# A change to a kernel

A Trainium2 kernel in raw Bass. Each change is traced through the code before it is run; then its result is given, and at the end why.

## The inputs

From the reference program:

~~~python
kernel_name = 'mk_prb_d1_jaxref_r8_3470d4'
~~~

The reference program's inputs, by name, type and shape:

~~~text
L0_attn_inputs: float32 [4, 1024, 128]
L0_attn_Wq: float32 [128, 128]
L0_attn_bq: float32 [128]
L0_attn_Wk: float32 [128, 128]
L0_attn_bk: float32 [128]
L0_attn_Wv: float32 [128, 128]
L0_attn_bv: float32 [128]
L0_attn_Wo: float32 [128, 128]
L0_attn_bo: float32 [128]
L0_ffn_w_gate: float32 [352, 128]
L0_ffn_w_up: float32 [352, 128]
L0_ffn_w_down: float32 [128, 352]
~~~

## The kernel

This version passes the check below. Parts that the changes do not touch are left out, as marked.

~~~python
from contextlib import ExitStack
import concourse.bass as bass
from concourse import mybir
F32 = mybir.dt.float32
BF16 = mybir.dt.bfloat16
I32 = mybir.dt.int32
ALU = mybir.AluOpType
ACT = mybir.ActivationFunctionType
AX = mybir.AxisListType
P = 128
B, S, E = 4, 1024, 128
H = 16
D = E // H
I = 352
NT = B * S // P
GT = 4
NG = B * S // (GT * P)
GW = GT * P
QUADS = H // 4
KT = S // P
HALF = S // 2
UNITS = 2 * KT
NU = B * QUADS * UNITS
BLK = 16
IC = [(0, 128), (128, 128), (256, I - 256)]
LN_EPS = 1e-5
LN_TILES = [slice(0, KT), slice(KT, NT)]
SCALE = float(D) ** -0.5
# ... lines 29 to 40 left out
assert len(K_PART) == C and ROW_END <= XROWS
W_GATE, W_UP, W_DOWN = 0, 3 * P, 6 * P
W_END = 6 * P + I
PW = 2 * P
JOB_0 = W_END + PW
PI = 2 * I
NP = NT // 2
QKV_IN = 16 * 6
W_IN = 16 * 7
X_LOADS = 4
PARTS_IN = 16 * 6
GATHERED = 16 * 4
BIAS_IN = 16 * 2
MAX_IN = 16 * 2
# ... lines 55 to 64 stand in the diff
    m, c = divmod(pos, 16)
    n, half = divmod(m, 2)
    x, g, qt = c % 2, c // 8, c // 2 % 4
    return m, n // QUADS, n % QUADS, half, x, g, qt
def unit_of(U):
# ... lines 70 to 96 stand in the diff
        act[key] = len(act)
    def to_dve(*key):
        dve[key] = len(dve)
    for g in range(2):
        for name in ("xnT", "q", "k", "v"):
            to_act(name, g)
    for pos in range(LEAD):
# ... lines 104 to 110 stand in the diff
            for j in (2 * i, 2 * i + 1):
# ... lines 112 to 120 stand in the diff
    with ExitStack() as ctx:
        def sb(name, shape, dt):
            return ctx.enter_context(nc.sbuf_tensor(name, shape, dt))
        def psum(name, shape, dt):
            return ctx.enter_context(nc.psum_tensor(name, shape, dt))
# ... lines 126 to 133 left out
        wq_s, wk_s, wv_s, wo_s = (sb(n, [P, P], F32) for n in ("wq_s", "wk_s", "wv_s", "wo_s"))
# ... lines 135 to 139 left out
        gT_s = sb("gT_s", [P, I], F32)
        uT_s = sb("uT_s", [P, I], F32)
        dT_s = sb("dT_s", [P, 3 * P], F32)
        x_s = sb("x_s", [P, NT * P], F32)
# ... lines 144 to 153 left out
        q_rows = nc.dram_tensor("q_rows", [P, C, B * S], BF16, kind="Internal").ap()
        k_rows = nc.dram_tensor("k_rows", [P, C, B * S], BF16, kind="Internal").ap()
# ... lines 156 to 167 left out
        ctxT_s = sb("ctxT_s", [P, GW], F32)
        o_s = [sb(f"o_s{i}", [P, GW], F32) for i in range(2)]
        xq = sb("xq", [P, PW], F32)
        xqT = sb("xqT", [P, PW], F32)
        tanh_s = sb("tanh_s", [P, PI], F32)
        gate_s = sb("gate_s", [P, PI], F32)
        hid = sb("hid", [P, PI], F32)
        hq = sb("hq", [P, 2, 3 * P], F32)
        hqT = [sb(f"hqT{i}", [P, 3 * P], F32) for i in range(2)]
# ... lines 177 to 195 left out
        bias_in = [sem(f"bias_in{i}") for i in range(QUADS)]
# ... lines 197 to 204 left out
        gathered = [sem(f"gathered{i}") for i in range(QUADS)]
# ... lines 206 to 209 left out
        st_free = sem("st_free")
        mx_full = sem("mx_full")
        mx_free = sem("mx_free")
# ... lines 213 to 231 left out
        def bank(*key):
            i = ST[key] % 3
            return low[:, 512 * i:512 * i + 512]
        def slot(*key):
            return mx[MX[key] % 2]
# ... lines 237 to 243 left out
        def _(sp):
            for i in range(2):
                sp.sem_inc(stored[i], 16)
# ... lines 247 to 254 left out
            for dst, src in ((wq_s, wq), (wk_s, wk), (wv_s, wv)):
                sp.dma_start(dst[:], src).then_inc(qkv_in, 16)
            for dst, src in ((bq_s, bq), (bk_s, bk), (bv_s, bv)):
                sp.dma_start(dst[:], src.rearrange("(p a) -> p a", a=1)).then_inc(qkv_in, 16)
            for g in range(2, NG):
                x_load(g)
            for base, w in ((W_GATE, wg), (W_UP, wu)):
                sp.dma_start(w_all[:, base:base + 2 * P].rearrange("p (c k) -> p c k", k=P),
                             w[0:2 * P, :].rearrange("(c p) k -> p c k", p=P)).then_inc(w_in, 16)
                sp.dma_start(w_all[0:IC[2][1], base + 2 * P:base + 3 * P], w[2 * P:I, :]).then_inc(w_in, 16)
            sp.dma_start(w_all[:, W_DOWN:W_DOWN + I], wd).then_inc(w_in, 16)
            sp.dma_start(wo_s[:], wo).then_inc(w_in, 16)
            sp.dma_start(bo_s[:], bo.rearrange("(a e) -> a e", a=1).to_broadcast([P, E])).then_inc(w_in, 16)
            def part_rows(part):
                return slice(*((0, 3), (3, 5), (5, 6))[part])
            def q_part(g, part):
                to = q_rows[:, part_rows(part), g * GW:(g + 1) * GW]
                sp.dma_start(to, qk_p[g % 2][0][:, part:part + 1, :].to_broadcast([P, to.shape[1], GW])).then_inc(
                    parts_out[g % 2], 16)
            def k_parts(g, part):
                to = k_rows[:, part_rows(part), g * GW:(g + 1) * GW]
                sp.dma_start(to, qk_p[g % 2][1][:, 0:to.shape[1], :]).then_inc(parts_out[g % 2], 16)
            def parts_to_dram(g):
                sp.wait_ge(two_parts_ok, g + 1)
# ... lines 279 to 282 left out
                sp.wait_ge(parts_ok, g + 1)
                q_part(g, 2)
                k_parts(g, 0)
            def gather(b, quad):
                r0, col = 32 * quad * C, b * S
                if b:
                    sp.wait_ge(st_free, ST["exp", ((b - 1) * QUADS + quad + 1) * UNITS - 1, 3] + 1)
                for i in range(2):
                    sp.wait_ge(parts_out[i], (b + 1) * PARTS_IN)
                for to, rows in ((q_op, q_flat), (k_op, k_flat)):
                    for x in range(2):
                        sp.dma_start(to[quad][XROWS * x:XROWS * x + HROWS, :, :],
                                     rows[r0:r0 + 4 * HROWS, col:col + S].rearrange(
                                         "(g x r) s -> x r g s", g=2, x=2)[x]).then_inc(gathered[quad], 16)
            def bias_rows_in(quad):
                for x in range(2):
                    sp.dma_start(k_op[quad][XROWS * x + ROW_BIAS:XROWS * x + ROW_MAX, :, :],
                                 bias_rows[4 * quad:4 * quad + 4].rearrange("(g x) c s -> x c g s", x=2)[x]).then_inc(
                                     bias_in[quad], 16)
            def max_rows(m):
                i, quad, half = m % 2, m // 2 % QUADS, m % 2
                sp.wait_ge(st_free, ST["turn", m] + 1)
                if m >= 2:
                    sp.wait_ge(m_in[i], m // 2 * MAX_IN)
                sp.dma_start(m_rows[i].rearrange("c x g t q -> (c x g t) q"), max_t[i][:]).then_inc(m_out[i], 16)
                sp.wait_ge(m_out[i], (m // 2 + 1) * 16)
                for part in range(2):
                    sp.dma_start(q_op[quad][ROW_MAX + part:P:XROWS, :, half * HALF:(half + 1) * HALF],
# ... lines 311 to 317 stand in the diff
            sp.dma_start(bias_rows, bias_p).then_inc(bias_out, 16)
            sp.wait_ge(ones_ok, 1)
            sp.wait_ge(bias_out, 16)
            for quad in range(QUADS):
                bias_rows_in(quad)
            for g in range(2):
                parts_to_dram(g)
# ... lines 325 to 343 stand in the diff
        @block.gpsimd
        def _(pool):
            steps = [0]
            def mark(ins):
                steps[0] += 1
                ins.then_inc(pool_step, 1)
            def settle():
                pool.wait_ge(pool_step, steps[0])
            def link(ins):
                mark(ins)
                settle()
            link(nc.gpsimd.memset(ident[:], 0.0))
            nc.gpsimd.affine_select(out=ident[:], in_=ident[:], compare_op=ALU.not_equal, fill=1.0, base=0,
                                    pattern=[[-1, P]], channel_multiplier=1).then_inc(ident_ok, 1)
            link(nc.gpsimd.memset(slope[:], 0.0))
            for h in range(H):
                link(nc.gpsimd.affine_select(out=slope[:], in_=slope[:], compare_op=ALU.not_equal, fill=SLOPES[h],
# ... lines 361 to 381 left out
            nc.gpsimd.tensor_scalar(bv_w[:], ident[:], 0.0, bv_s[:, 0:1], ALU.mult, ALU.add).then_inc(bv_ok, 1)
            def scale_to_grid(job):
                pool.wait_ge(inv_ok, job + 1)
                if job == 0:
                    n = W_END // BLK
                    mark(nc.gpsimd.tensor_tensor(blocks(zb[:, 0:W_END]), blocks(w_all[:]), spread(inv[:, 0:n]), ALU.mult))
                    mark(nc.gpsimd.tensor_tensor(blocks(zb[:, W_END:JOB_0]), blocks(pair_x(0)),
                                                 spread(inv[:, n:n + PW // BLK]), ALU.mult))
                else:
                    n = PI // BLK
                    mark(nc.gpsimd.tensor_tensor(blocks(zb[:, 0:PI]), blocks(hid[:]), spread(inv[:, 0:n]), ALU.mult))
                    if job < NP:
                        mark(nc.gpsimd.tensor_tensor(blocks(zb[:, PI:PI + PW]), blocks(pair_x(job)),
                                                     spread(inv[:, n:n + PW // BLK]), ALU.mult))
                settle()
                pool.sem_inc(z_ok, 1)
            def round_on_grid(job):
                w = job_cols(job)
                z, m = zb[:, 0:w], mb[:, 0:w]
                pool.wait_ge(pow_ok, job + 1)
                link(nc.gpsimd.tensor_scalar(m, m, 1.0, ROUND, ALU.max, ALU.mult))
                link(nc.gpsimd.tensor_tensor(z, z, m, ALU.add))
                link(nc.gpsimd.tensor_tensor(z, z, m, ALU.subtract))
                n = PI // BLK
                if job == 0:
                    n = W_END // BLK
                    mark(nc.gpsimd.tensor_tensor(blocks(w_all[:]), blocks(z[:, 0:W_END]), spread(sc[:, 0:n]), ALU.mult))
                    link(nc.gpsimd.tensor_tensor(blocks(xq[:]), blocks(z[:, W_END:JOB_0]),
                                                 spread(sc[:, n:n + PW // BLK]), ALU.mult))
                else:
                    if job >= 2:
                        pool.wait_ge(st_full, ST["hT", job - 2, 1] + 1)
                    mark(nc.gpsimd.tensor_tensor(
                        hq[:, :, 0:I].rearrange("p t (n k) -> p t n k", k=BLK),
                        z[:, 0:PI].rearrange("p (t n k) -> p t n k", t=2, k=BLK),
                        sc[:, 0:n].rearrange("p (t n) -> p t n", t=2).unsqueeze(3).to_broadcast([P, 2, n // 2, BLK]),
                        ALU.mult))
                    if job < NP:
                        pool.wait_ge(st_full, ST["xT", job - 1] + 1)
                        mark(nc.gpsimd.tensor_tensor(blocks(xq[:]), blocks(z[:, PI:PI + PW]),
                                                     spread(sc[:, n:n + PW // BLK]), ALU.mult))
                    settle()
                pool.sem_inc(quant_ok, 1)
            def add_bias(b):
                pool.wait_ge(bo_ok, 1)
                for i in range(2):
                    group = x_s[:, b * S + i * GW:b * S + (i + 1) * GW].rearrange("p (t e) -> p t e", e=E)
                    ins = nc.gpsimd.tensor_tensor(group, group, bo_s[:].unsqueeze(1).to_broadcast([P, GT, E]), ALU.add)
# ... lines 430 to 439 left out
            def three_parts(g, j, name):
                i = g % 2
                f, r, p = qk_f[i][j][:], qk_r[i][j][:], qk_p[i][j]
                pool.wait_ge(st_free, ST[name, g] + 1)
                if j == 0:
                    pool.wait_ge(parts_out[i], g // 2 * PARTS_IN)
                link(nc.gpsimd.tensor_copy(p[:, 0, :], f))
                link(nc.gpsimd.tensor_tensor(r, f, p[:, 0, :], ALU.subtract))
                link(nc.gpsimd.tensor_copy(p[:, 1, :], r))
                link(nc.gpsimd.tensor_tensor(p[:, 2, :], r, p[:, 1, :], ALU.subtract))
# ... lines 450 to 452 left out
            def swish(p):
                pool.wait_ge(st_free, ST["gate", p, 1] + 1)
                link(nc.gpsimd.tensor_scalar(tanh_s[:], tanh_s[:], 1.0, None, ALU.add))
                nc.gpsimd.tensor_tensor(gate_s[:], tanh_s[:], gate_s[:], ALU.mult).then_inc(swish_ok, 1)
            scale_to_grid(0)
            round_on_grid(0)
            link(nc.gpsimd.memset(v_op[1][:], 0.0))
            nc.gpsimd.memset(v_op[1][:, :, :, D:D + 1], 1.0).then_inc(v_zero_ok, 1)
            for U in range(NU):
# ... lines 462 to 481 stand in the diff
                act.wait_ge(var_ok, part + 1)
                ln_part = ln[:, :, LN_TILES[part]]
                nc.scalar.activation(ln_part[:, 1, :], ln_part[:, 0, :], ACT.Sqrt).then_inc(std_ok, 1)
            def full(*key):
                act.wait_ge(st_full, ST[key] + 1)
            def normalize(g):
                for t in range(GT):
                    ins = nc.scalar.activation(xn_s[0][:, (g * GT + t) * P:(g * GT + t + 1) * P],
                                               x_s[:, (g * GT + t) * P:(g * GT + t + 1) * P], ACT.Identity,
                                               scale=rstd[:, g * GT + t:g * GT + t + 1],
                                               bias=nmr[:, g * GT + t:g * GT + t + 1])
                ins.then_inc(xn_ok, 1)
            def keep_xnT(g):
                full("xnT", g)
                if g >= 2:
                    act.wait_ge(st_full, ST["v", g - 2] + 1)
                nc.scalar.copy(xnT_s[g % 2][:], bank("xnT", g)).then_inc(st_free, 1)
            def keep_q(g):
                full("q", g)
                if g >= 2:
                    act.wait_ge(parts_ok, g - 1)
                if g < 2:
                    nc.scalar.activation(qk_p[g][0][:, 0, :], bank("q", g), ACT.Identity, bias=bqs_s[:, 0:1], scale=SCALE)
                nc.scalar.activation(qk_f[g % 2][0][:], bank("q", g), ACT.Identity, bias=bqs_s[:, 0:1],
                                     scale=SCALE).then_inc(st_free, 1)
            def keep_k(g):
                full("k", g)
                if g < 2:
                    nc.scalar.activation(qk_p[g][1][:, 0, :], bank("k", g), ACT.Identity, bias=bk_s[:, 0:1])
                nc.scalar.activation(qk_f[g % 2][1][:], bank("k", g), ACT.Identity, bias=bk_s[:, 0:1]).then_inc(st_free, 1)
            def keep_v(g):
                b, i = g // 2, g % 2
                full("v", g)
                act.wait_ge(v_zero_ok, min(b, 1) + 1)
                if b >= 2:
                    act.wait_ge(pv_done, (b - 1) * QUADS * UNITS)
                nc.scalar.copy(v_op[b % 2][:, i * GT:(i + 1) * GT, :, 0:D].rearrange("p t h d -> p (t h) d"),
                               bank("v", g).rearrange("p (c d) -> p c d", d=D)).then_inc(st_free, 1)
            def exponential(U, j):
                if U < NU:
                    x, g = HEAD[j]
                    full("exp", U, j)
                    nc.scalar.activation(probs[U % 3][:, 2 * g + x, :], bank("exp", U, j), ACT.Exp).then_inc(st_free, 1)
            def keep_turn(m):
                full("turn", m)
# ... lines 527 to 532 stand in the diff
            act.wait_ge(bqs_ok, 1)
            act.wait_ge(ln_ok, 1)
            normalize(0)
            keep_xnT(0)
            normalize(1)
            keep_q(0)
            keep_k(0)
            keep_v(0)
            keep_xnT(1)
            keep_q(1)
            keep_k(1)
            keep_v(1)
# ... lines 545 to 551 stand in the diff
                    exponential(U, j)
                    if j == 0 and U % KT == 1 and U > KT:
                        m = U // KT - 1
                        act.wait_ge(pv_done, U - 1)
# ... lines 556 to 603 stand in the diff
            def mark(ins):
                count[0] += 1
                ins.then_inc(dve_step, 1)
            def settle():
                dve.wait_ge(dve_step, count[0])
            def link(ins):
                mark(ins)
                settle()
            def full(*key):
                dve.wait_ge(mx_full, MX[key] + 1)
            def norm_stats(part):
                tiles = LN_TILES[part]
                for load in range(tiles.start * X_LOADS // NT, tiles.stop * X_LOADS // NT):
                    dve.wait_ge(x_in[load], 16 * NG // X_LOADS)
                    for t in range(load * NT // X_LOADS, (load + 1) * NT // X_LOADS):
                        mark(nc.vector.bn_stats(stats[:, t, :], x_s[:, t * P:(t + 1) * P]))
# ... lines 620 to 623 left out
                nc.vector.tensor_scalar(ln[:, 0, tiles], mv[:, tiles, 1], LN_EPS, None, ALU.add).then_inc(var_ok, 1)
            def norm_scale(part):
# ... lines 626 to 635 left out
                nc.vector.tensor_scalar(nmr[:, tiles], w1, -1.0, None, ALU.mult).then_inc(ln_ok, 1)
# ... lines 637 to 643 left out
            def two_parts(g):
                for j, name in ((0, "q"), (1, "k")):
                    dve.wait_ge(st_free, ST[name, g] + 1)
# ... lines 647 to 649 left out
            def block_maxima(job):
                if job == 0:
                    dve.wait_ge(w_in, W_IN)
                    dve.wait_ge(pad_ok, 2)
                    n = W_END // BLK
                    mark(nc.vector.tensor_reduce(am[:, 0:n], blocks(w_all[:]), AX.X, ALU.max, apply_absolute_value=True))
                    dve.wait_ge(xn_ok, 1)
                    mark(nc.vector.tensor_reduce(am[:, n:n + PW // BLK], blocks(pair_x(0)), AX.X, ALU.max,
                                                 apply_absolute_value=True))
                else:
                    n = PI // BLK
                    mark(nc.vector.tensor_reduce(am[:, 0:n], blocks(hid[:]), AX.X, ALU.max, apply_absolute_value=True))
                    if job < NP:
                        dve.wait_ge(xn_ok, job // 4 * 2 + job % 4 // 2 + 1)
                        mark(nc.vector.tensor_reduce(am[:, n:n + PW // BLK], blocks(pair_x(job)), AX.X, ALU.max,
                                                     apply_absolute_value=True))
# ... lines 666 to 682 left out
            def reduce_chunk(pos):
                m, b, quad, half, x, g, qt = chunk(pos)
                to = neg_max[m % 2][:, 8 * x + 4 * g + qt:8 * x + 4 * g + qt + 1]
                full("max", pos)
                nc.vector.tensor_reduce(to, slot("max", pos)[:], AX.X, ALU.max, negate=True).then_inc(mx_free, 1)
                if pos % 16 == 15:
                    dve.wait_ge(mx_free, MX["max", pos] + 1)
                    if m >= 2:
                        dve.wait_ge(st_full, ST["turn", m - 2] + 1)
                    link(nc.vector.tensor_copy(neg_parts[m % 2][:, 0:16], neg_max[m % 2][:]))
                    nc.vector.tensor_tensor(neg_parts[m % 2][:, 16:32], neg_max[m % 2][:], neg_parts[m % 2][:, 0:16],
                                            ALU.subtract).then_inc(parts_max_ok, 1)
# ... lines 695 to 712 stand in the diff
                    heads = slot("pvT", p)[:, 0:512].rearrange("p (t h c) -> p t h c", h=4, c=32)
                    if b >= 2 and quad == 0 and half == 0:
                        dve.wait_ge(st_full, ST["ctxT", 2 * b - 3] + 1)
                    link(nc.vector.reciprocal(pv_r[:].rearrange("p (t h) -> p t h", h=4), heads[:, :, :, D]))
                    nc.vector.tensor_tensor(
                        ctx_s[b % 2][:, 4 * half:4 * half + 4, 32 * quad:32 * quad + 32].rearrange(
                            "p t (h d) -> p t h d", d=D), heads[:, :, :, 0:D],
# ... lines 720 to 730 stand in the diff
                    dve.sem_inc(mx_free, 1)
                    dve.sem_inc(bo_ok, 1)
            mark(nc.vector.memset(v_op[0][:], 0.0))
            norm_stats(0)
            norm_scale(0)
            settle()
# ... lines 737 to 743 left out
            norm_scale(1)
            block_maxima(0)
            block_scales(0)
            block_inverses(0)
            for pos in range(LEAD):
# ... lines 749 to 755 stand in the diff
                        job_on_vector(job)
# ... lines 757 to 768 stand in the diff
                if ST[key] >= 3:
                    pe.wait_ge(st_free, ST[key] - 2)
            def free_slot(*key):
                if MX[key] >= 2:
                    pe.wait_ge(mx_free, MX[key] - 1)
            def project(name, g):
                i = g % 2
                free_bank(name, g)
                if name == "xnT":
                    pe.wait_ge(xn_ok, g + 1)
                    for t in range(GT):
                        c = (i * GT + t) * P
                        ins = nc.tensor.transpose(bank("xnT", g)[:, t * P:(t + 1) * P], xn_s[g // 2 % 2][:, c:c + P], ident[:])
                    ins.then_inc(st_full, 1)
                    return
                pe.wait_ge(st_free, ST["xnT", g] + 1)
# ... lines 785 to 792 left out
            def half_chunk(pos, kh):
                m, b, quad, half, x, g, qt = chunk(pos)
# ... lines 795 to 797 left out
                if pos % 32 == 0 and kh == 0:
                    pe.wait_ge(bias_in[quad], BIAS_IN)
                    pe.wait_ge(gathered[quad], (b + 1) * GATHERED)
# ... lines 801 to 803 left out
                if kh == 1:
                    ins.then_inc(mx_full, 1)
            def turn(m):
# ... lines 807 to 809 left out
                nc.tensor.transpose(bank("turn", m)[0:32, 0:64].bitcast(BF16), neg_parts[m % 2][:],
                                    ident_b[:]).then_inc(st_full, 1)
            def score(U, j):
                b, quad, half, kt = unit_of(U)
# ... lines 814 to 819 left out
                nc.tensor.matmul(bank("exp", U, j), k_op[quad][r, g, kt * P:(kt + 1) * P],
                                 q_op[quad][r, g, half * HALF:(half + 1) * HALF], start=True, stop=True).then_inc(st_full, 1)
            def value_product(U):
                b, quad, half, kt = unit_of(U)
                if kt == 0 and U:
                    pe.wait_ge(pv_kept, U // KT)
                if U % (QUADS * UNITS) == 0:
                    pe.wait_ge(st_free, ST["v", 2 * b + 1] + 1)
                pe.wait_ge(st_free, ST["exp", U, 3] + 1)
                for hh in range(4):
                    ins = nc.tensor.matmul(pv[32 * hh:32 * hh + 32, :], v_op[b % 2][:, kt, 4 * quad + hh, :],
                                           probs[U % 3][:, hh, :], start=(kt == 0), stop=(kt == KT - 1),
                                           tile_position=(0, 32 * hh))
                ins.then_inc(pv_done, 1)
            def job_on_array(job):
                kind, p = job[0], job[1] if len(job) > 1 else 0
                if kind == "xT":
                    free_bank("xT", p)
                    pe.wait_ge(quant_ok, p + 1)
                    for t in range(2):
                        ins = nc.tensor.transpose(bank("xT", p)[:, t * P:(t + 1) * P], xq[:, t * P:(t + 1) * P], ident[:])
                    ins.then_inc(st_full, 1)
                elif kind == "gate":
                    t = job[2]
                    free_bank("gate", p, t)
                    pe.wait_ge(st_free, max(ST["xT", p], ST["gT",]) + 1)
# ... lines 846 to 857 stand in the diff
                    pe.wait_ge(quant_ok, p + 2)
                    for c in range(3):
                        ins = nc.tensor.transpose(bank("hT", p, t)[:, c * P:(c + 1) * P], hq[:, t, c * P:(c + 1) * P],
# ... lines 861 to 872 stand in the diff
                elif kind == "turn":
                    turn(p)
                elif kind == "pvT":
                    free_slot("pvT", p)
                    pe.wait_ge(pv_kept, p + 1)
                    for t in range(4):
                        ins = nc.tensor.transpose(slot("pvT", p)[:, t * P:(t + 1) * P], pv_s[:, t * P:(t + 1) * P], ident[:])
                    ins.then_inc(mx_full, 1)
                elif kind == "ctxT":
                    free_bank("ctxT", p)
                    pe.wait_ge(mx_free, MX["pvT", p // 2 * 8 + 6 + p % 2] + 1)
                    for t in range(4):
                        ins = nc.tensor.transpose(bank("ctxT", p)[:, t * P:(t + 1) * P],
# ... lines 886 to 895 stand in the diff
                    free_slot("bvo")
                    pe.wait_ge(bv_ok, 1)
                    pe.wait_ge(w_in, W_IN)
                    nc.tensor.matmul(slot("bvo")[:, 0:P], bv_w[:], wo_s[:], start=True, stop=True).then_inc(mx_full, 1)
                elif kind in ("gT", "uT"):
                    free_bank(kind)
                    pe.wait_ge(quant_ok, 1)
                    base = W_GATE if kind == "gT" else W_UP
                    for c, (i0, n) in enumerate(IC):
                        ins = nc.tensor.transpose(bank(kind)[:, i0:i0 + n], w_all[0:n, base + c * P:base + (c + 1) * P],
                                                  ident[0:n, 0:n])
                    ins.then_inc(st_full, 1)
                elif kind == "dT":
                    free_bank("dT")
                    pe.wait_ge(quant_ok, 1)
                    for c, (i0, n) in enumerate(IC):
                        ins = nc.tensor.transpose(bank("dT")[0:n, c * P:(c + 1) * P],
# ... lines 913 to 915 left out
            project("xnT", 0)
# ... lines 917 to 920 left out
            for name in ("xnT", "q", "k", "v"):
                project(name, 1)
            for pos in range(LEAD):
                for kh in range(2):
# ... lines 925 to 931 stand in the diff
                        if pos < CHUNKS:
# ... lines 933 to 939 stand in the diff
                for job in end(U):
                    job_on_array(job)
_INS = ["L0_attn_inputs", "L0_attn_Wq", "L0_attn_bq", "L0_attn_Wk", "L0_attn_bk", "L0_attn_Wv", "L0_attn_bv",
        "L0_attn_Wo", "L0_attn_bo", "L0_ffn_w_gate", "L0_ffn_w_up", "L0_ffn_w_down"]
_OUTS = [((B, S, E), "float32")]
def kernel(**inputs):
# ... lines 946 to 951 left out
    for name in _INS:
        a = _np.ascontiguousarray(inputs[name])
        arrays[f"in_{name}_dram"] = a
        args.append(nc.dram_tensor(f"in_{name}_dram", a.shape, _mybir.dt.from_np(a.dtype), kind="ExternalInput").ap())
    for i, (shape, dtype) in enumerate(_OUTS):
        dt = _mybir.dt.from_np(_np.dtype(dtype))
        args.append(nc.dram_tensor(f"out_{i}_dram", shape, dt, kind="ExternalOutput").ap())
# ... lines 959 to 961 left out
~~~

## The check

Each version is built for the chip and then run in the instruction-level simulator with its race detector on. The run must end, and the outputs must be finite and agree with the reference within bounds. A version can fail by a data race, a semaphore race, a deadlock, NaN or inf, wrong values, a read of memory that it has not written, or a refusal by the build. The simulator fills memory that was never written with NaN and refuses most reads of bytes that still belong to an earlier tile.

## Change 1, to the kernel above

~~~diff
--- before.py
+++ after.py
@@ -55,10 +55,9 @@
 LEAD = 23
 CHUNKS = 2 * B * QUADS * UNITS
 HALVES = 2 * B * QUADS
-def ffn_unit(p):
-    return 10 + 15 * p
-def group_unit(g):
-    return 19 + 60 * (g // 2 - 1) + 15 * (g % 2)
+FFN_FIRST, FFN_STEP = 4, 15
+MIDDLE = ("gate", "q", "k", "v", "gT", "uT", "dT", "bvo")
+IN_DVE_RING = ("up", "down", "pvT", "wo", "bvo")
 def turn_unit(m):
     return (16 * m + 15 - LEAD) // 2 + 1
 def chunk(pos):
@@ -70,27 +69,55 @@
     n, u = divmod(U, UNITS)
     return n // QUADS, n % QUADS, u // KT, u % KT
 HEAD = ((1, 0), (1, 1), (0, 0), (0, 1))
-def extras(U):
-    out = []
-    p, f = divmod(U - ffn_unit(0), ffn_unit(1) - ffn_unit(0))
-    if 0 <= p < NP:
-        out += {0: [("xT", p)], 1: [("gate", p, 0)], 2: [("gate", p, 1)], 5: [("up", p)], 12: [("hT", p, 0)],
-                13: [("hT", p, 1)], 14: [("down", p)]}.get(f, [])
-    for g in range(2, NG):
-        out += {0: [("xnT", g)], 1: [("q", g)], 2: [("k", g)], 9: [("v", g)]}.get(U - group_unit(g), [])
-    out += [("turn", m) for m in range(LEAD // 16, HALVES) if turn_unit(m) == U]
-    m, f = U // KT - 1, U % KT
-    if m >= 0:
-        out += [("pvT", m)] * (f == 2)
+def norm_unit(b):
+    return 1 if b == 1 else 60 * b - 59
+def parts_unit(g):
+    return 60 * (g // 2 - 1) + 16 + 15 * (g % 2)
+def plan():
+    at, busy = {}, set()
+    def put(first, *job):
+        place = job[0] in MIDDLE
+        while (first, place) in busy:
+            first += 1
+        busy.add((first, place))
+        at[job] = first
+        return first
+    for U, job in enumerate(("bvo", "gT", "uT", "dT")):
+        put(U, job)
+    for m in range(HALVES):
+        if turn_unit(m) >= 0:
+            put(turn_unit(m), "turn", m)
+        U = put(KT * (m + 1) + 2, "pvT", m)
         if m // 2 % QUADS == QUADS - 1:
-            out += {4: [("ctxT", m // 8 * 2 + m % 2)], 5: [("wo", m // 8 * 2 + m % 2)]}.get(f, [])
-    out += {0: [("bvo",)], 7: [("gT",)], 8: [("uT",)], 9: [("dT",)]}.get(U, [])
-    return out
-IN_DVE_RING = ("up", "down", "pvT", "wo", "bvo")
+            hb = m // 8 * 2 + m % 2
+            U = put(U + 1, "ctxT", hb)
+            for i in range(2):
+                U = put(U + 1, "wo", hb, i)
+    for b in range(1, B):
+        for g in (2 * b, 2 * b + 1):
+            U = norm_unit(b) + 1 + 8 * (g % 2)
+            for name in ("xnT", "q", "k", "v"):
+                U = put(U + 1, name, g)
+            assert at["k", g] < parts_unit(g), at
+    for p in range(NP):
+        U = put(FFN_FIRST + FFN_STEP * p, "xT", p)
+        U = put(U + 1, "gate", p, 0)
+        U = put(U + 1, "gate", p, 1)
+        U = put(U + 2, "up", p, 0)
+        U = put(U + 1, "up", p, 1)
+        U = put(U + 7, "hT", p, 0)
+        U = put(U + 1, "hT", p, 1)
+        U = put(U + 1, "down", p, 0)
+        U = put(U + 1, "down", p, 1)
+    return at
+AT = plan()
+JOBS = {}
+for _job, _unit in AT.items():
+    JOBS.setdefault(_unit, []).append(_job)
 def middle(U):
-    return [job for job in extras(U) if job[0] in IN_DVE_RING]
+    return [job for job in JOBS.get(U, ()) if job[0] in MIDDLE]
 def end(U):
-    return [job for job in extras(U) if job[0] not in IN_DVE_RING]
+    return [job for job in JOBS.get(U, ()) if job[0] not in MIDDLE]
 def rings():
     act, dve = {}, {}
     def to_act(*key):
@@ -104,7 +131,9 @@
         to_dve("max", pos)
         if pos == 17:
             to_act("turn", 0)
-    for U in range(NU + KT):
+    def to_ring(job):
+        (to_dve if job[0] in IN_DVE_RING else to_act)(*job)
+    for U in range(NU + 2 * KT):
         for i in range(2):
             if LEAD + 2 * U + i < CHUNKS:
                 to_dve("max", LEAD + 2 * U + i)
@@ -112,9 +141,9 @@
                 if U < NU:
                     to_act("exp", U, j)
             for job in middle(U) if i == 0 else ():
-                to_dve(*job)
+                to_ring(job)
         for job in end(U):
-            to_act(*job)
+            to_ring(job)
     return act, dve
 ST, MX = rings()
 def attn_ffn(nc, x, wq, bq, wk, bk, wv, bv, wo, bo, wg, wu, wd, out):
@@ -311,7 +340,7 @@
                                  m_rows[i][part].rearrange("x g t q -> x g (t q)")).then_inc(m_in[i], 16)
             def store(hb):
                 g, i = hb, hb % 2
-                sp.wait_ge(mx_free, MX["wo", hb] + 1)
+                sp.wait_ge(mx_free, MX["wo", hb, 1] + 1)
                 sp.dma_start(out_tok[g * GT:(g + 1) * GT].rearrange("t p e -> p t e"),
                              o_s[i].rearrange("p (t e) -> p t e", e=E)).then_inc(stored[i], 16)
             sp.wait_ge(bias_ok, 1)
@@ -325,19 +354,19 @@
             for quad in range(QUADS):
                 gather(0, quad)
             max_rows(0)
-            for U in range(NU + KT):
-                for m in range(LEAD // 16, HALVES):
-                    if turn_unit(m) + 1 == U:
-                        max_rows(m)
+            for U in range(NU + 2 * KT):
+                for job in end(U - 1):
+                    if job[0] == "turn":
+                        max_rows(job[1])
                 for g in range(2, NG):
-                    if group_unit(g) + 8 == U:
+                    if parts_unit(g) + 4 == U:
                         parts_to_dram(g)
                 for b in range(1, B):
                     for quad in range(QUADS):
-                        if max(group_unit(2 * b + 1) + 9, (b - 1) * QUADS * UNITS + (quad + 1) * UNITS + 1) == U:
+                        if max(parts_unit(2 * b + 1) + 5, (b - 1) * QUADS * UNITS + (quad + 1) * UNITS + 1) == U:
                             gather(b, quad)
-                for job in extras(U - 1):
-                    if job[0] == "wo":
+                for job in end(U - 1):
+                    if job[0] == "wo" and job[2] == 1:
                         store(job[1])
             for i in range(2):
                 sp.wait_ge(stored[i], 16 + 16 * NG // 2)
@@ -462,20 +491,19 @@
                 b, u = divmod(U, QUADS * UNITS)
                 if u == 2:
                     add_bias(b)
+                for p in range(NP):
+                    if U == AT["gate", p, 1] + 1:
+                        swish(p)
+                    if U == AT["up", p, 1] + 1:
+                        scale_to_grid(p + 1)
+                    if U == AT["up", p, 1] + 3:
+                        round_on_grid(p + 1)
                 for g in range(2, NG):
-                    if U == group_unit(g) - 2:
+                    if U == norm_unit(g // 2):
                         normalize(g)
-                    if U == group_unit(g) + 4:
+                    if U == parts_unit(g):
                         three_parts(g, 0, "q")
-                    if U == group_unit(g) + 4:
                         three_parts(g, 1, "k")
-                for p in range(NP):
-                    if U == ffn_unit(p) + 3:
-                        swish(p)
-                    if U == ffn_unit(p) + 6:
-                        scale_to_grid(p + 1)
-                    if U == ffn_unit(p) + 8:
-                        round_on_grid(p + 1)
         @block.scalar
         def _(act):
             def std(part):
@@ -527,6 +555,48 @@
                 if m >= 2:
                     act.wait_ge(m_out[m % 2], m // 2 * 16)
                 nc.scalar.copy(max_t[m % 2][:], bank("turn", m)[0:32, 0:64].bitcast(BF16)).then_inc(st_free, 1)
+            def job_on_scalar(job):
+                kind, p = job[0], job[1] if len(job) > 1 else 0
+                if kind == "xT":
+                    full("xT", p)
+                    if p:
+                        act.wait_ge(mx_full, MX["up", p - 1, 1] + 1)
+                    nc.scalar.copy(xqT[:], bank("xT", p)[:, 0:PW]).then_inc(st_free, 1)
+                elif kind == "gate":
+                    t = job[2]
+                    full("gate", p, t)
+                    if p:
+                        act.wait_ge(mx_free, MX["up", p - 1, 1] + 1)
+                    nc.scalar.activation(tanh_s[:, t * I:(t + 1) * I], bank("gate", p, t)[:, 0:I], ACT.Tanh, scale=0.5)
+                    nc.scalar.copy(gate_s[:, t * I:(t + 1) * I], bank("gate", p, t)[:, 0:I]).then_inc(st_free, 1)
+                elif kind == "hT":
+                    t = job[2]
+                    full("hT", p, t)
+                    if p:
+                        act.wait_ge(mx_full, MX["down", p - 1, t] + 1)
+                    nc.scalar.copy(hqT[t][:], bank("hT", p, t)[:, 0:3 * P]).then_inc(st_free, 1)
+                elif kind == "xnT":
+                    keep_xnT(p)
+                elif kind == "q":
+                    keep_q(p)
+                elif kind == "k":
+                    keep_k(p)
+                elif kind == "v":
+                    keep_v(p)
+                elif kind == "turn":
+                    keep_turn(p)
+                elif kind == "ctxT":
+                    full("ctxT", p)
+                    if p:
+                        act.wait_ge(mx_full, MX["wo", p - 1, 1] + 1)
+                    nc.scalar.copy(ctxT_s[:], bank("ctxT", p)).then_inc(st_free, 1)
+                elif kind in ("gT", "uT"):
+                    full(kind)
+                    nc.scalar.copy((gT_s if kind == "gT" else uT_s)[:], bank(kind)[:, 0:I]).then_inc(st_free, 1)
+                elif kind == "dT":
+                    full("dT")
+                    nc.scalar.copy(dT_s[:, 0:2 * P], bank("dT")[:, 0:2 * P])
+                    nc.scalar.copy(dT_s[0:96, 2 * P:3 * P], bank("dT")[0:96, 2 * P:3 * P]).then_inc(st_free, 1)
             std(0)
             act.wait_ge(qkv_in, QKV_IN)
             nc.scalar.mul(bqs_s[:], bq_s[:], SCALE).then_inc(bqs_ok, 1)
@@ -545,7 +615,7 @@
             std(1)
             nc.scalar.activation(exp_warm[:], bqs_s[:], ACT.Exp)
             keep_turn(0)
-            for U in range(NU + KT):
+            for U in range(NU + 2 * KT):
                 if 3 <= U < NU:
                     act.wait_ge(pv_done, U - 2)
                 for j in range(4):
@@ -556,48 +626,10 @@
                         if m:
                             act.wait_ge(mx_full, MX["pvT", m - 1] + 1)
                         nc.scalar.copy(pv_s[:], pv).then_inc(pv_kept, 1)
+                    for job in middle(U) if j == 1 else ():
+                        job_on_scalar(job)
                 for job in end(U):
-                    kind, p = job[0], job[1] if len(job) > 1 else 0
-                    if kind == "xT":
-                        full("xT", p)
-                        if p:
-                            act.wait_ge(mx_full, MX["up", p - 1] + 1)
-                        nc.scalar.copy(xqT[:], bank("xT", p)[:, 0:PW]).then_inc(st_free, 1)
-                    elif kind == "gate":
-                        t = job[2]
-                        full("gate", p, t)
-                        if p:
-                            act.wait_ge(mx_free, MX["up", p - 1] + 1)
-                        nc.scalar.activation(tanh_s[:, t * I:(t + 1) * I], bank("gate", p, t)[:, 0:I], ACT.Tanh, scale=0.5)
-                        nc.scalar.copy(gate_s[:, t * I:(t + 1) * I], bank("gate", p, t)[:, 0:I]).then_inc(st_free, 1)
-                    elif kind == "hT":
-                        t = job[2]
-                        full("hT", p, t)
-                        if p:
-                            act.wait_ge(mx_full, MX["down", p - 1] + 1)
-                        nc.scalar.copy(hqT[t][:], bank("hT", p, t)[:, 0:3 * P]).then_inc(st_free, 1)
-                    elif kind == "xnT":
-                        keep_xnT(p)
-                    elif kind == "q":
-                        keep_q(p)
-                    elif kind == "k":
-                        keep_k(p)
-                    elif kind == "v":
-                        keep_v(p)
-                    elif kind == "turn":
-                        keep_turn(p)
-                    elif kind == "ctxT":
-                        full("ctxT", p)
-                        if p:
-                            act.wait_ge(mx_full, MX["wo", p - 1] + 1)
-                        nc.scalar.copy(ctxT_s[:], bank("ctxT", p)).then_inc(st_free, 1)
-                    elif kind in ("gT", "uT"):
-                        full(kind)
-                        nc.scalar.copy((gT_s if kind == "gT" else uT_s)[:], bank(kind)[:, 0:I]).then_inc(st_free, 1)
-                    elif kind == "dT":
-                        full("dT")
-                        nc.scalar.copy(dT_s[:, 0:2 * P], bank("dT")[:, 0:2 * P])
-                        nc.scalar.copy(dT_s[0:96, 2 * P:3 * P], bank("dT")[0:96, 2 * P:3 * P]).then_inc(st_free, 1)
+                    job_on_scalar(job)
         @block.vector
         def _(dve):
             count = [0]
@@ -695,18 +727,21 @@
             def job_on_vector(job):
                 kind, p = job[0], job[1] if len(job) > 1 else 0
                 if kind == "up":
-                    full("up", p)
+                    t = job[2]
+                    full("up", p, t)
                     dve.wait_ge(swish_ok, p + 1)
                     dve.wait_ge(z_ok, p + 1)
-                    link(nc.vector.scalar_tensor_tensor(
-                        hid.rearrange("p (t c) -> p t c", c=I), gate_s.rearrange("p (t c) -> p t c", c=I), 0.5,
-                        slot("up", p)[:].rearrange("p (t c) -> p t c", c=512)[:, :, 0:I], ALU.mult, ALU.mult))
+                    half = slice(t * I, (t + 1) * I)
+                    mark(nc.vector.scalar_tensor_tensor(hid[:, half], gate_s[:, half], 0.5, slot("up", p, t)[:, 0:I],
+                                                        ALU.mult, ALU.mult))
+                    settle()
                     dve.sem_inc(mx_free, 1)
                 elif kind == "down":
-                    full("down", p)
+                    t = job[2]
+                    full("down", p, t)
                     dve.wait_ge(xb_ok, p // 4 + 1)
-                    to = x_s[:, p * PW:(p + 1) * PW]
-                    nc.vector.tensor_tensor(to, slot("down", p)[:, 0:PW], to, ALU.add).then_inc(mx_free, 1)
+                    to = x_s[:, p * PW + t * P:p * PW + (t + 1) * P]
+                    nc.vector.tensor_tensor(to, slot("down", p, t)[:, 0:P], to, ALU.add).then_inc(mx_free, 1)
                 elif kind == "pvT":
                     b, quad, half = p // 8, p // 2 % QUADS, p % 2
                     full("pvT", p)
@@ -720,11 +755,12 @@
                         pv_r[:].rearrange("p (t h) -> p t h", h=4).unsqueeze(3).to_broadcast([P, 4, 4, D]),
                         ALU.mult).then_inc(mx_free, 1)
                 elif kind == "wo":
-                    full("wo", p)
+                    i = job[2]
+                    full("wo", p, i)
                     dve.wait_ge(stored[p % 2], (p // 2 + 1) * 16)
-                    dve.wait_ge(mx_free, MX["down", 2 * p + 1] + 1)
-                    nc.vector.tensor_tensor(o_s[p % 2][:], slot("wo", p)[:, 0:512], x_s[:, p * GW:(p + 1) * GW],
-                                            ALU.add).then_inc(mx_free, 1)
+                    dve.wait_ge(mx_free, MX["down", 2 * p + 1, 1] + 1)
+                    nc.vector.tensor_tensor(o_s[p % 2][:, i * PW:(i + 1) * PW], slot("wo", p, i)[:, 0:PW],
+                                            x_s[:, p * GW + i * PW:p * GW + (i + 1) * PW], ALU.add).then_inc(mx_free, 1)
                 elif kind == "bvo":
                     full("bvo")
                     link(nc.vector.tensor_tensor(bo_s[:], slot("bvo")[:, 0:P], bo_s[:], ALU.add))
@@ -749,7 +785,7 @@
                 if pos == 8:
                     powers(0)
                 reduce_chunk(pos)
-            for U in range(NU + KT):
+            for U in range(NU + 2 * KT):
                 for i in range(2):
                     pos = LEAD + 2 * U + i
                     for job in middle(U) if i == 1 else ():
@@ -757,12 +793,14 @@
                     if pos < CHUNKS:
                         reduce_chunk(pos)
                     for p in range(NP):
-                        if U == ffn_unit(p) + 5 and i == 1:
-                            block_maxima(p + 1)
-                        if U == ffn_unit(p) + 6:
+                        if U == AT["up", p, 1] + 1:
                             (block_scales if i == 0 else block_inverses)(p + 1)
-                        if U == ffn_unit(p) + 8 and i == 0:
+                        if U == AT["up", p, 1] + 3 and i == 0:
                             powers(p + 1)
+                for job in end(U):
+                    job_on_vector(job)
+                    if job[0] == "up" and job[2] == 1:
+                        block_maxima(job[1] + 1)
         @block.tensor
         def _(pe):
             def free_bank(*key):
@@ -846,12 +884,11 @@
                     nc.tensor.matmul(bank("gate", p, t)[:, 0:I], xqT[:, t * P:(t + 1) * P], gT_s[:],
                                      start=True, stop=True).then_inc(st_full, 1)
                 elif kind == "up":
-                    free_slot("up", p)
+                    t = job[2]
+                    free_slot("up", p, t)
                     pe.wait_ge(st_free, max(ST["xT", p], ST["uT",]) + 1)
-                    for t in range(2):
-                        ins = nc.tensor.matmul(slot("up", p)[:, 512 * t:512 * t + I], xqT[:, t * P:(t + 1) * P], uT_s[:],
-                                               start=True, stop=True)
-                    ins.then_inc(mx_full, 1)
+                    nc.tensor.matmul(slot("up", p, t)[:, 0:I], xqT[:, t * P:(t + 1) * P], uT_s[:],
+                                     start=True, stop=True).then_inc(mx_full, 1)
                 elif kind == "hT":
                     t = job[2]
                     free_bank("hT", p, t)
@@ -861,12 +898,12 @@
                                                   ident[:])
                     ins.then_inc(st_full, 1)
                 elif kind == "down":
-                    free_slot("down", p)
-                    pe.wait_ge(st_free, max(ST["hT", p, 1], ST["dT",]) + 1)
-                    for t in range(2):
-                        for c, (_, n) in enumerate(IC):
-                            ins = nc.tensor.matmul(slot("down", p)[:, t * P:(t + 1) * P], hqT[t][0:n, c * P:(c + 1) * P],
-                                                   dT_s[0:n, c * P:(c + 1) * P], start=(c == 0), stop=(c == 2))
+                    t = job[2]
+                    free_slot("down", p, t)
+                    pe.wait_ge(st_free, max(ST["hT", p, t], ST["dT",]) + 1)
+                    for c, (_, n) in enumerate(IC):
+                        ins = nc.tensor.matmul(slot("down", p, t)[:, 0:P], hqT[t][0:n, c * P:(c + 1) * P],
+                                               dT_s[0:n, c * P:(c + 1) * P], start=(c == 0), stop=(c == 2))
                     ins.then_inc(mx_full, 1)
                 elif kind in ("xnT", "q", "k", "v"):
                     project(kind, p)
@@ -886,10 +923,12 @@
                                                   ctx_s[p // 2 % 2][:, 4 * (p % 2) + t, :], ident[:])
                     ins.then_inc(st_full, 1)
                 elif kind == "wo":
-                    free_slot("wo", p)
+                    i = job[2]
+                    free_slot("wo", p, i)
                     pe.wait_ge(st_free, ST["ctxT", p] + 1)
-                    for t in range(4):
-                        ins = nc.tensor.matmul(slot("wo", p)[:, t * P:(t + 1) * P], ctxT_s[:, t * P:(t + 1) * P], wo_s[:],
+                    for t in range(2):
+                        c = (2 * i + t) * P
+                        ins = nc.tensor.matmul(slot("wo", p, i)[:, t * P:(t + 1) * P], ctxT_s[:, c:c + P], wo_s[:],
                                                start=True, stop=True)
                     ins.then_inc(mx_full, 1)
                 elif kind == "bvo":
@@ -925,7 +964,7 @@
                     half_chunk(pos, kh)
                 if pos == 17:
                     turn(0)
-            for U in range(NU + KT):
+            for U in range(NU + 2 * KT):
                 for i in range(2):
                     pos = LEAD + 2 * U + i
                     for kh in range(2):
@@ -933,7 +972,7 @@
                             half_chunk(pos, kh)
                         if U < NU:
                             score(U, 2 * i + kh)
-                    if 0 < U <= NU and i == (0 if middle(U) else 1):
+                    if 0 < U <= NU and i == 1:
                         value_product(U - 1)
                     for job in middle(U) if i == 0 else ():
                         job_on_array(job)
~~~

### Trace

1. Hunks in diff order.
- Constants: `ffn_unit` and `group_unit` go; `FFN_FIRST, FFN_STEP = 4, 15` and `MIDDLE` arrive; `IN_DVE_RING` only moves up.
- `plan()` assigns each job a unit, one job per (unit, place); `middle` and `end` read `JOBS`.
- `rings()` fills `ST`/`MX` through `to_ring`, over `NU + 2 * KT` = 272 units.
- SP: `store` waits for `MX["wo", hb, 1]`; `max_rows`, `parts_to_dram` and `gather` move.
- Pool: `swish`, `scale_to_grid`, `round_on_grid` are keyed on `AT`; `three_parts` on `parts_unit`.
- ACT: `job_on_scalar`, called after j == 1 for middle jobs and at the unit's end. Buffers: `xqT`, `tanh_s`, `gate_s`, `hqT`, `ctxT_s`.
- DVE: `up`, `down`, `wo` split in two; end jobs run after both chunks; `block_maxima` follows the second `up`.
- PE: the same splits in the `mx` slots; `value_product` always at i == 1.

2. Do ring order and issue order agree? `rings()` places a unit's chunk 0, exp 0 and 1, middle jobs, chunk 1, exp 2 and 3, end jobs. PE issues middle jobs after i = 0's scores and end jobs last. ACT runs middle jobs after `exponential(U, 1)`. DVE runs middle jobs at i = 1 before `reduce_chunk`, then end jobs. Kinds that an engine does not own fall through its if/elif chain. The orders agree for `st_free`/`st_full` and `mx_free`/`mx_full`.

3. Does the later `value_product` block ACT? For U = 17, ACT's copy of `pv` waits `pv_done` ≥ 16; `value_product(15)` is issued in unit 16. PE's `value_product(16)` in unit 17 waits `pv_kept` ≥ 2, given by that copy at j = 0. For exp, `pv_done` ≥ U − 2 needs `value_product(U-3)`, issued in unit U − 2. No cycle here.

4. Are the split buffers guarded? `hqT[t]` waits for `MX["down", p - 1, t]`, the only down matmuls that read that half. `xqT` waits for `up, p-1, 1`, after both gate matmuls in PE order; the TensorE page of the Trainium skill says matmuls complete in program order. `tanh_s`/`gate_s` wait for `mx_free` of `up, p-1, 1`. In `up`, each half of `hid` waits `z_ok` ≥ p + 1, so the previous grid scaling has read `hid`; `settle()` precedes `dve.sem_inc(mx_free, 1)` and `block_maxima`. The bounds are 352 columns in a slot, `(i+1)*PW` = 512 for `o_s`. These close.

5. The waits now depend on the units that `plan()` finds. DVE's wo has `dve.wait_ge(mx_free, MX["down", 2 * p + 1, 1] + 1)`. Every visible increment of `mx_free` comes from DVE, in ring order. Question: does `down(2hb+1, 1)` always come before `wo(hb, 0)`? No assert in `plan()` tests this, so the units are worked out by hand.

6. Fixed end jobs. `turn_unit(m)` = 8m − 3: 5, 13, 21, 29, 37, 45, 53. `pvT` m sits at 8m + 10: 10, 18, 26, 34, 42, 50. For m = 6 (hb 0): pvT 58, ctxT 59, wo 60 and 61. For m = 7 (hb 1): pvT 66, ctxT 67, wo 68 and 69. Turn 8 wants 61, gets 62; pvT 8 takes 74; turn 9 wants 69, gets 70. The groups: g = 2 has xnT at end 3, with q, k, v in middle 4, 5, 6; g = 3 has xnT 11, middle 12, 13, 14; g = 4 has `norm_unit(2)` = 61, so xnT at 63 and middle 64, 65, 66; g = 5 has xnT 71. The assert holds for these: k at 5, 13, 65, 73 against 16, 31, 76, 91.

7. FFN pairs, each searching upward from its wish.
- p = 0: xT 4; gate wishes 5, gets 7, then 8; up wishes 10 (pvT), 11 (xnT), gets 12; then 13 is a turn, so 14; hT wishes 21 (turn), gets 22, 23; down 24, 25.
- p = 1: xT 19; gate 20, 21; up wishes 23, passes 23 to 26, gets 27, 28; hT 35, 36; down wishes 37 (turn), gets 38, 39.
- p = 2: xT wishes 34; 34 to 39 are taken, so 40; gate 41, 42; up 44, then 46 since 45 is a turn; hT wishes 53, gets 54, 55; down 56, 57.
- p = 3: xT 49; gate 50, 51; up wishes 53. Taken: 53 turn, 54 and 55 hT, 56 and 57 down, 58 pvT, 59 ctxT, 60 and 61 wo, 62 turn, 63 xnT. The first free unit is 64, then 65. hT wishes 72, gets 72, 73. down wishes 74 (pvT), gets 75, then 76.

8. For hb = 0, wo at 60 waits for `down, 1, 1` at 39: satisfied in order. For hb = 1, wo at 68 waits for `down, 3, 1` at 76. `rings()` gives `MX["down", 3, 1]` an index larger than `MX["wo", 1, 0]`. At unit 68 DVE stops on `mx_free` ≥ that index + 1. The missing increments include its own wo operation and the down operations of units 75 and 76, all behind this wait in the same DVE program. Nothing printed on SP, Pool, ACT or PE increments `mx_free`. The wait can never be met, whatever the timing.

9. Could another engine's part rescue it? PE can run ahead by at most two `mx` slots, since `free_slot` waits for `mx_free` ≥ MX − 1; it then stops too, and ACT stops behind PE. All engines come to rest.

10. Does anything break earlier? `xT` 3 at end of unit 49 needs `quant_ok` ≥ 4 from `round_on_grid(3)` in Pool's unit 46 + 3 = 49, with `powers(3)` in DVE's unit 49, i = 0; neither depends on `xT` 3. `xT` 1 at 19 needs round 1, keyed at 14 + 3 = 17. Both proceed. A dictionary miss would need a last `down` at unit 272 or later; p = 15 wishes xT at 229 and its chain is about 15 units plus collisions, so this looks unlikely, though it was not worked out in full. SP's `store(0)` follows wo(0, 1) normally.

11. The split buffers and ring orders hold as traced. The certain fault is the placement of `up, 3, 0` at 64, which pushes `down, 3, 1` to 76, behind `wo, 1, 0` at 68 on the engine that waits for it. No race or wrong operand was found before unit 68. The forecast is a deadlock on `mx_free`.

Verdict before the run: it deadlocks (chance of passing: 3 in 100).

### Result

The version deadlocked.

~~~text
DeadlockException: Deadlock detected!
simulate(): machine quiescent with 40 timeline(s) still parked — deadlock:
  core 0 I-1913: parked on SemWait { wait: SyncWait { sync_type: semaphore, id: 138, ant_name: Some("st_full"), wait_mode: sem_ge_imm, wait_value: Some(331), wait_reg: None }, receive_overhead_ns: 8 }
  core 0 I-226: parked on SemWait { wait: SyncWait { sync_type: semaphore, id: 141, ant_name: Some("mx_free"), wait_mode: sem_ge_imm, wait_value: Some(190), wait_reg: None }, receive_overhead_ns: 0 }
  core 0 I-4675: parked on SemWait { wait: SyncWait { sync_type: semaphore, id: 141, ant_name: Some("mx_free"), wait_mode: sem_ge_imm, wait_value: Some(207), wait_reg: None }, receive_overhead_ns: 7 }
  core 0 I-758: parked on SemWait { wait: SyncWait { sync_type: semaphore, id: 139, ant_name: Some("st_free"), wait_mode: sem_ge_imm, wait_value: Some(386), wait_reg: None }, receive_overhead_ns: 35 }
[cut]
~~~

## Trying a fix

Step 8 found it: 207 is DVE's `mx_free` wait, `MX["down", 3, 1] + 1`, in `wo, 1, 0`; 190 is SP's `store(1)`. The message is cut. `plan()` must place `wo` after its `down`. Floors also order `xT` after rounding and `v` after `pv_done`.

~~~diff
--- before.py
+++ after.py
@@ -91,15 +91,17 @@
         if m // 2 % QUADS == QUADS - 1:
             hb = m // 8 * 2 + m % 2
-            U = put(U + 1, "ctxT", hb)
-            for i in range(2):
-                U = put(U + 1, "wo", hb, i)
+            put(U + 1, "ctxT", hb)
     for b in range(1, B):
         for g in (2 * b, 2 * b + 1):
             U = norm_unit(b) + 1 + 8 * (g % 2)
             for name in ("xnT", "q", "k", "v"):
-                U = put(U + 1, name, g)
+                first = max(U + 1, (b - 1) * QUADS * UNITS + 1) if name == "v" else U + 1
+                U = put(first, name, g)
             assert at["k", g] < parts_unit(g), at
     for p in range(NP):
-        U = put(FFN_FIRST + FFN_STEP * p, "xT", p)
+        U = FFN_FIRST + FFN_STEP * p
+        if p:
+            U = max(U, at["up", p - 1, 1] + 3)
+        U = put(U, "xT", p)
         U = put(U + 1, "gate", p, 0)
         U = put(U + 1, "gate", p, 1)
@@ -110,4 +112,8 @@
         U = put(U + 1, "down", p, 0)
         U = put(U + 1, "down", p, 1)
+        if p % 2:
+            U = max(U, at["ctxT", p // 2])
+            for i in range(2):
+                U = put(U + 1, "wo", p // 2, i)
     return at
 AT = plan()
~~~

By hand, `wo, 1` moves to 78 and 79, behind `down, 3, 1` at 76; every later `wo` follows its `down` and precedes the next `ctxT`. The last is at 261, inside 272. Moving `wo` frees earlier slots: without its floor `v, 6` would land at 127, before `pv_done` can reach 128; it gets 129. `xT, 4` goes to 68, where `round_on_grid(4)` runs. The risk is a wait in left-out lines, likely in Pool's `normalize`. Chance of passing: 80 in 100.

The patched version deadlocked.

~~~text
DeadlockException: Deadlock detected!
simulate(): machine quiescent with 5 timeline(s) still parked — deadlock:
  Core 0: ACT is stuck at I-3996 (EventSemaphore, just before kernel.py:634): pv_done (Sem142) is 256 and must be >= 264. Everything found on this core that adds to it has run; PE I-12092 (Matmult, kernel.py:874) is the last in program order.
  Core 0: PE is stuck at I-12131 (EventSemaphore, just after kernel.py:937): barrier_Pool_Activation_PE_DVE_SP_release (Sem97) is 0 and must be >= 1. PL I-12138 (EventSemaphore) would add 4, but comes 1 instruction after I-12137, where PL is stuck.
  Core 0: PL is stuck at I-12137 (EventSemaphore): barrier_Pool_Activation_PE_DVE_SP_gather (Sem96) is 3 and must be >= 4. ACT I-12128 (Drain, just after kernel.py:634) would add 1, but comes 3 instructions after I-3996, where ACT is stuck.
[cut]
~~~

### A second try, on top of the first

The first fault is gone; the run shows one that it hid. PE and PL stand at the closing barrier, whose gather count is 3 of 4; ACT is missing. The message is cut. ACT waits for `pv_done` ≥ 264, and PE's last increment has made it 256, which is `NU`. The change lengthened ACT's loop from `NU + KT` = 264 to `NU + 2 * KT` = 272 units. `U % KT == 1` now also holds at U = 265, where `act.wait_ge(pv_done, U - 1)` asks for 264, though `value_product` stops at `U <= NU`. The last real copy of `pv` is at 257, for m = 31. The copy needs an upper bound; the longer loop must stay, since the late jobs need units. The other printed loops bound their work with `CHUNKS` or `NU`.

~~~diff
--- before.py
+++ after.py
@@ -627,5 +627,5 @@
                 for j in range(4):
                     exponential(U, j)
-                    if j == 0 and U % KT == 1 and U > KT:
+                    if j == 0 and U % KT == 1 and KT < U <= NU + 1:
                         m = U // KT - 1
                         act.wait_ge(pv_done, U - 1)
~~~

The bound keeps the copies at U = 9 to 257, 32 in all, one for each `pvT`, and drops only the one at 265. ACT has no other unbounded work there: `exponential` tests `U < NU`, and by the hand placement the last end job is before 264. PE and PL had already reached the barrier, and its count of 3 suggests that DVE and SP had too. What remains is a race report or wrong values, which a deadlock may have hidden. Chance of passing: 88 in 100.

The patched version passed the check.

The run confirms both waits are mended; the patched version was not run on a chip. The patch cures the fault and keeps the split jobs, but `wo, 1` and its store come ten units later. The `xT` and `v` floors were not tested alone, and `plan()` still lacks an assert that `wo` precedes the next `ctxT`. "The other printed loops bound their work with `CHUNKS` or `NU`" is too wide: end jobs and SP's loop follow job placement. "The longer loop must stay, since the late jobs need units" does not hold for the patched placement: by hand its last job is at 261 and SP's last store at 262, so `NU + KT` = 264 units would hold them all.

## Why change 1 failed

The rule comes from the code: an engine that runs in program order cannot wait for its own later increment. In the starting kernel the fixed units put `down` 3 and `wo` 1 both in unit 69, `down` first.

The second rule is that a wait must not ask for more than its producer ever gives. The old loop ended at U = 263, before 265.

A chip would hang too; that is not run. The hang page of the Trainium skill lists unsatisfiable semaphore waits as a cause.

The trace in hindsight. Step 8 decided it, on the units found by hand in steps 6 and 7; the message and the runs bear it out.

Step 3 tested the `pv` copy only at U = 17 and missed the wait at U = 265, which the lengthened loop brought in. It showed only once the first deadlock was mended.

Step 10 left the late units of `plan()` unworked. The patched version ended, so its own placement holds; that does not settle the late units of the failing version.

To carry over. When a computed placement replaces a fixed schedule, compare for each in-order engine the position of every cross-job wait with the position of the increment it needs. When a loop is lengthened, run every condition and wait in its body through the added trips.
